# A change to a kernel

A Trainium2 kernel in raw Bass. Each change is traced through the code before it is run; then its result is given, and at the end why.

## The inputs

The reference program's inputs, by name, type and shape:

~~~text
L0_attn_a_x: float32 [4, 1024, 256]
L0_attn_a_kernel: float32 [3, 16, 256, 64]
L0_attn_a_WO: float32 [1, 1024, 256]
L0_attn_b_w_down_q: float32 [128, 256]
L0_attn_b_w_down_kv: float32 [128, 256]
L0_attn_b_w_up_q: float32 [1024, 128]
L0_attn_b_w_up_k: float32 [1024, 128]
L0_attn_b_w_up_v: float32 [1024, 128]
L0_attn_b_w_out: float32 [256, 1024]
L0_attn_b_ln_scale: float32 [256]
L0_attn_b_ln_bias: float32 [256]
L0_ffn_w1: float32 [256, 1024]
L0_ffn_b1: float32 [1024]
L0_ffn_w2: float32 [1024, 256]
L0_ffn_b2: float32 [256]
~~~

## The kernel

This version passes the check below. Parts that the changes do not touch are left out, as marked.

~~~python
from contextlib import ExitStack
import numpy as np
import concourse.bass as bass
from concourse import mybir
F32 = mybir.dt.float32
F32R = mybir.dt.float32r
ACT = mybir.ActivationFunctionType
ALU = mybir.AluOpType
AX_X = mybir.AxisListType.X
P = 128
B, S, E = 4, 1024, 256
H, D = 16, 64
FF = 1024
TILES = B * S // P
BLOCK = 512
BLOCKS = B * S // BLOCK
BT = BLOCK // P
EC = E // P
FC = FF // P
KT = S // P
HALVES = S // BLOCK
EPS = 1e-5
PAIRS = H // 2
NPAIR = B * PAIRS
STEPS = 2 * KT
NSTEP = NPAIR * STEPS
GQ = 2
GW = GQ * P
GS = 2 * GQ
PG = STEPS // GS
NGROUP = NPAIR * PG
BODIES = NPAIR // 2
PRING = 4
NM = 4
T_LAG, PV_LAG, O_LAG, WO_LAG = 2, 6, 10, 12
assert B % 2 == 0 and PAIRS % 2 == 0 and PG == 4 and GS == 4
class Chain:
    def __init__(self, eng, sem):
        self.eng, self.sem, self.n = eng, sem, 0
# ... lines 40 to 46 left out
def live(t, per_body, c, total):
    return not isinstance(t, int) or 0 <= per_body * t + c < total
def wait_for(eng, sem, t, per_body, c):
    wait(eng, sem, t * per_body + c)
def tile_of(tensor, index, count=1):
    return tensor[:, bass.ds(index, count), :].rearrange("p a b -> p (a b)")
def pool_round(pool, hi, src, zero):
    return pool.tensor_tensor(hi, src, zero[:].to_broadcast(list(src.shape)), ALU.add)
def split3(w_hi, w_lo):
    return (w_hi, 0), (w_lo, 0), (w_hi, 1)
class BlockNorm:
    def __init__(self, nc, ctx, name, consts):
        sb = lambda n, shape: ctx.enter_context(nc.sbuf_tensor(f"{name}_{n}", shape, F32))
        sem = lambda n: ctx.enter_context(nc.semaphore(f"{name}_{n}"))
        self.consts = consts
        self.parts = sb("parts", [P, BT, 2, 3])
        self.both, self.diff, self.sq = sb("both", [P, BT, 3]), sb("diff", [P, BT]), sb("sq", [P, BT])
        self.var = sb("var", [P, BT])
        self.ve, self.rstd, self.shift = sb("ve", [P, BT]), sb("rstd", [P, BT]), sb("shift", [P, BT])
        self.s_stats, self.s_rstd, self.s_shift = sem("s_stats"), sem("s_rstd"), sem("s_shift")
        self.s_var = sem("s_var")
# ... lines 68 to 81 left out
        zero, eps, minus_half = self.consts
# ... lines 83 to 93 left out
def run_bodies(eng, window, bodies, ahead):
    if ahead:
        window(eng, -1, 1)
    for u in range(2):
        window(eng, 0, u)
    with eng.Fori(1, bodies - 1) as t:
        for u in range(2):
            window(eng, t, u)
    for u in range(2):
        window(eng, bodies - 1, u)
    window(eng, bodies, 0)
# ... lines 105 to 113 left out
def features_a(nc, x_in, x, ident, consts, scratch):
    with ExitStack() as ctx:
        sb = lambda n, shape, dt=F32: ctx.enter_context(nc.sbuf_tensor(f"fa_{n}", shape, dt))
        sem = lambda n: ctx.enter_context(nc.semaphore(f"fa_{n}"))
        norm = BlockNorm(nc, ctx, "fa_n", consts)
        h = sb("h", [P, 2, BT, E])
        hT = sb("hT", [P, 2, 2 * EC, BLOCK], F32R)
        ps = ctx.enter_context(nc.psum_tensor("fa_ps", [P, 2, EC, BLOCK], F32))
# ... lines 122 to 141 left out
        def pool_window(pool, t, u):
            if live(t, 2, u, BLOCKS):
                norm.power(pool, t, u)
        def pe_window(pe, t, u):
            if live(t, 2, u, BLOCKS):
                wait_for(pe, s_h, t, 2 * (BT + 1), (BT + 1) * (u + 1))
                wait_for(pe, s_lo, t, 2 * EC, EC * (u - 1))
                transpose_block(pe, ps[:, u, :, :], h[:, u, :, :], ident, s_t)
        def act_window(act, t, u):
            if live(t, 2, u, BLOCKS):
                wait_for(act, s_out[u], t, 16, 0)
                for k in range(EC):
                    wait_for(act, s_t, t, 2 * EC, EC * u + k + 1)
                    act.activation(hT[:, u, 2 * k, :], ps[:, u, k, :], ACT.Copy).then_inc(s_hi, 1)
# ... lines 156 to 165 left out
        def _(sp):
            run_bodies(sp, sp_window, BLOCKS // 2, False)
            for s in s_out:
                sp.wait_ge(s, 16 * BLOCKS // 2)
        @block.gpsimd
        def _(pool):
            run_bodies(pool, pool_window, BLOCKS // 2, False)
        @block.vector
        def _(dve):
            run_bodies(dve, dve_window, BLOCKS // 2, False)
        @block.scalar
        def _(act):
            run_bodies(act, act_window, BLOCKS // 2, False)
        @block.tensor
        def _(pe):
            run_bodies(pe, pe_window, BLOCKS // 2, False)
def ffn(nc, name, x, ident, consts, w1, b1, w2, b2, out=None, inner=None):
    with ExitStack() as ctx:
        sb = lambda n, shape, dt=F32: ctx.enter_context(nc.sbuf_tensor(f"{name}_{n}", shape, dt))
        psum = lambda n, shape: ctx.enter_context(nc.psum_tensor(f"{name}_{n}", shape, F32))
        sem = lambda n: ctx.enter_context(nc.semaphore(f"{name}_{n}"))
        LAG, GR = 3, 4
        CHUNKS = BLOCKS * FC
# ... lines 189 to 193 left out
        hT = sb("hT", [P, 2, 2 * EC, BLOCK], F32R)
# ... lines 195 to 198 left out
        py = psum("py", [P, BT, BLOCK])
# ... lines 200 to 383 left out
        def _(sp):
            for src, dst in ((w1.rearrange("(c p) f -> p c f", p=P), w1r), (w2.rearrange("(c p) f -> p c f", p=P), w2r),
                             (b1, b1s), (b2.partition_broadcast(P), b2s)):
                sp.dma_start(dst[:], src).then_inc(s_w, 16)
            if inner is not None:
                sp.dma_start(wdr[:], w_down).then_inc(s_wd, 16)
                sp.dma_start(affine[:], ln_affine).then_inc(s_wd, 16)
            run_bodies(sp, sp_window, BLOCKS // 2, True)
            if out is not None:
                sp.wait_ge(s_res, 16 * BLOCKS)
            if inner is not None:
                sp_window(sp, BLOCKS // 2, 1)
                sp.wait_ge(s_out, 16 * BLOCKS)
# ... lines 397 to 400 left out
        def _(pool):
            pool.wait_ge(s_w, 64)
            if inner is not None:
                flat = lambda w: w[:].rearrange("p a b c -> p (a b c)")
                pool.wait_ge(s_wd, 32)
                pool_round(pool, flat(wdh), wdr[:], consts[0]).then_inc(s_wds, 1)
                pool.wait_ge(s_wds, 1)
                pool.tensor_tensor(flat(wdl), wdr[:], flat(wdh).bitcast(F32), ALU.subtract).then_inc(s_wds, 1)
            run_bodies(pool, pool_window, BLOCKS // 2, True)
        @block.scalar
        def _(act):
            act.wait_ge(s_w, 64)
            for hi, raw in ((w1h, w1r), (w2h, w2r)):
                for a, b in zip(halves(hi), halves(raw)):
                    act.activation(a, b, ACT.Copy).then_inc(s_whi, 1)
            if inner is not None:
                act.wait_ge(s_wd, 32)
            run_bodies(act, act_window, BLOCKS // 2, True)
            if inner is not None:
                act_window(act, BLOCKS // 2, 1)
        @block.vector
        def _(dve):
            dve.wait_ge(s_w, 64)
            n = 0
            for hi, lo, raw in ((w1h, w1l, w1r), (w2h, w2l, w2r)):
                for a, b, c in zip(halves(lo), halves(raw), halves(hi)):
                    n += 1
                    dve.wait_ge(s_whi, n)
                    dve.tensor_tensor(a, b, c.bitcast(F32), ALU.subtract).then_inc(s_wlo, 1)
            run_bodies(dve, dve_window, BLOCKS // 2, True)
            if inner is not None:
                dve_window(dve, BLOCKS // 2, 1)
        @block.tensor
        def _(pe):
            pe.wait_ge(s_wlo, 4)
            if inner is not None:
                pe.wait_ge(s_wds, 2)
            run_bodies(pe, pe_window, BLOCKS // 2, True)
            if inner is not None:
                pe_window(pe, BLOCKS // 2, 1)
def attention(nc, name, x, ident, zero, scratch, w_qkv, w_out, scale, rope):
    with ExitStack() as ctx:
        sb = lambda n, shape, dt=F32: ctx.enter_context(nc.sbuf_tensor(f"{name}_{n}", shape, dt))
        psum = lambda n, shape: ctx.enter_context(nc.psum_tensor(f"{name}_{n}", shape, F32))
        sem = lambda n: ctx.enter_context(nc.semaphore(f"{name}_{n}"))
        WC = w_qkv.shape[2]
        NQ = 8 if rope is not None else 4
        if rope is not None:
            unit_steps = {1: 0, 2: 1, 3: 2, 5: 3, 6: 4, 7: 5, 9: 6, 10: 7}
            v_steps = {11: 0, 13: 1}
            convert_steps = {3: 0, 6: 1, 8: 2, 11: 3}
        else:
            unit_steps = {1: 0, 2: 1, 3: 2, 5: 3}
            v_steps = {6: 0, 7: 1}
            convert_steps = {1: 0, 2: 1, 3: 2, 5: 3}
        hT = sb("hT", [P, 4, S], F32R)
        wraw, woraw = sb("wraw", [P, WC]), sb("woraw", [P, E])
        wh, wl = sb("wh", [P, 2, WC], F32R), sb("wl", [P, 2, WC], F32R)
        woh, wol = sb("woh", [P, 2, E], F32R), sb("wol", [P, 2, E], F32R)
        nat_h, nat_l = sb("nat_h", [P, 2, BLOCK], F32R), sb("nat_l", [P, 2, BLOCK], F32R)
        q_h = sb("q_h", [P, 2, 2, S], F32R)
        q_l = sb("q_l", [P, 2, 2, S], F32R)
        k_s = sb("k_s", [P, 2, 2, S], F32R)
        v = sb("v", [P, 2, KT, P])
        p = sb("p", [P, PRING, S])
        pT = sb("pT", [P, 2, 2, KT, GW])
        nmax = sb("nmax", [P, NM])
        rsum, rinv = sb("rsum", [P, 2 * GS]), sb("rinv", [P, 2 * GS])
        r_sb = sb("r_sb", [P, GW])
        o_sb = sb("o_sb", [P, 2, GW])
        o_h, o_l = sb("o_h", [P, 2, GW], F32R), sb("o_l", [P, 2, GW], F32R)
        if rope is not None:
            cos_t, sin_t = sb("cos_t", [P, S]), sb("sin_t", [P, S])
            rot_a, rot_b, rot = sb("rot_a", [P, BLOCK]), sb("rot_b", [P, BLOCK]), sb("rot", [P, BLOCK])
        ps_s = psum("ps_s", [P, 2, S])
        ps_t = psum("ps_t", [P, 2, 4, P])
        ps_o = psum("ps_o", [P, 2 * GW])
        ps_m = psum("ps_m", [P, BLOCK])
        s_ht, s_raw, s_rawo = sem("s_ht"), sem("s_raw"), sem("s_rawo")
        s_rope = sem("s_rope")
        s_wsplit, s_wosplit = sem("s_wsplit"), sem("s_wosplit")
        s_proj, s_rot, s_rr, s_nat = sem("s_proj"), sem("s_rot"), sem("s_rr"), sem("s_nat")
        s_vp, s_v = sem("s_vp"), sem("s_v")
        s_stack = [sem("s_stack0"), sem("s_stack1")]
        s_scores, s_max, s_exp, s_tr, s_tev = (sem(n) for n in ("s_scores", "s_max", "s_exp", "s_tr", "s_tev"))
        s_recip, s_pv, s_rc, s_oev, s_osplit = (sem(n) for n in ("s_recip", "s_pv", "s_rc", "s_oev", "s_osplit"))
        s_wo, s_x = sem("s_wo"), sem("s_x")
        QD, KD = 8, 4
        SD = 16 * (QD + KD)
        def users(t, u):
            for s in range(STEPS):
                c = STEPS * u + s
                if s % GS == 0:
                    g = (c - WO_LAG) // GS
                    if live(t, 2 * PG, g, NGROUP):
                        yield s, (s_x, 2 * PG, g + 1)
                elif s in unit_steps and live(t, 2, u + 1, NPAIR):
                    j = unit_steps[s]
                    if rope is not None:
                        yield s, (s_rot, 2 * NQ, NQ * (u + 1) + j + 1)
                    else:
                        yield s, (s_nat, 2 * 8, 8 * (u + 1) + 2 * j + 2)
                elif s in v_steps and live(t, 2, u + 1, NPAIR):
                    yield s, (s_v, 2 * 2, 2 * (u + 1) + v_steps[s] + 1)
        def wait_ps_m(pe, t, u, s):
            last = None
            for at, (sm, per_body, c) in users(t, u):
                if at >= s:
                    break
                last = (sm, per_body, c)
            if last is None:
                tt, uu = (t, 0) if u == 1 else (t - 1, 1)
                for at, (sm, per_body, c) in users(tt, uu):
                    last = (sm, per_body, c if u == 1 else c - per_body)
            if last is not None:
                wait_for(pe, last[0], t, last[1], last[2])
        def scores(pe, t, c):
            par, buf, cc = (c // STEPS) % 2, c % 2, c % STEPS
            head, qt = (cc % GS) // GQ, GQ * (cc // GS) + cc % GQ
            if cc == 0:
                pair = c // STEPS
                for s in s_stack:
                    wait_for(pe, s, t, 2 * SD, SD * (pair + 1))
            wait_for(pe, s_exp, t, 2 * STEPS, c - 1)
            cols = slice(qt * P, (qt + 1) * P)
            for first, q in ((True, q_h), (False, q_l)):
                for kh in range(HALVES):
                    keys = slice(kh * BLOCK, (kh + 1) * BLOCK)
                    mm = pe.matmul(ps_s[:, buf, keys], q[:, par, head, cols], k_s[:, par, head, keys],
                                   start=first, stop=not first)
            mm.then_inc(s_scores, 1)
        def transposes(pe, t, c):
            wait_for(pe, s_exp, t, 2 * STEPS, c + 1)
            for h in range(2):
                wait_for(pe, s_tev, t, 4 * STEPS, 2 * c + h - 1)
                for k in range(4):
                    kt = 4 * h + k
                    mm = pe.transpose(ps_t[:, h, k, :], p[:, c % PRING, kt * P:(kt + 1) * P], ident[:])
                mm.then_inc(s_tr, 1)
        def pv(pe, t, g, j):
            par = (g // PG) % 2
            if j == 0:
                wait_for(pe, s_tev, t, 4 * STEPS, 2 * GS * (g + 1))
                wait_for(pe, s_oev, t, 2 * PG, g)
                wait_for(pe, s_v, t, 4, 2 * (g // PG + 1))
            for kt in range(2 * j, 2 * j + 2):
                for head in range(2):
                    rows = slice(D * head, D * (head + 1))
                    pe.matmul(ps_o[rows, 0:GW], v[:, par, kt, rows], pT[:, g % 2, head, kt, :],
                              start=kt == 0, stop=kt == KT - 1)
            if j == GS - 1:
                wait_for(pe, s_recip, t, 2 * PG, g + 1)
                for qi in range(GQ):
                    for head in range(2):
                        i = GS * (g % 2) + GQ * head + qi
                        mm = pe.matmul(ps_o[D * head:D * (head + 1), GW + qi * P:GW + (qi + 1) * P],
                                       rinv[:, i:i + 1].to_broadcast([P, D]), ident[:], start=True, stop=True)
                mm.then_inc(s_pv, 1)
        def out_project(pe, t, u, s, g):
            wait_for(pe, s_osplit, t, 4 * PG, 2 * g + 2)
            wait_for(pe, s_wosplit, t, 4, 2 * (g // PG + 1))
            wait_ps_m(pe, t, u, s)
            par = (g // PG) % 2
            for qi in range(GQ):
                rows = slice(qi * P, (qi + 1) * P)
                for n, (o, w) in enumerate(((o_h, woh), (o_h, wol), (o_l, woh))):
                    mm = pe.matmul(ps_m[:, qi * E:(qi + 1) * E], o[:, g % 2, rows], w[:, par, :],
                                   start=n == 0, stop=n == 2)
            mm.then_inc(s_wo, 1)
        def project_qk(pe, t, u, s, j):
            pair = u + 1
            if j == 0:
                wait_for(pe, s_ht, t, 16, 16 * (pair // 2 + 1))
                wait_for(pe, s_wsplit, t, 4, 2 * (pair + 1))
            wait_ps_m(pe, t, u, s)
# ... lines 576 to 584 left out
            for n, (wb, fb, w, f) in enumerate(prods):
                mm = pe.matmul(ps_m[:, :], w[:, par, wb * P:(wb + 1) * P], hT[:, fb + f, cols],
                               start=n == 0, stop=n == len(prods) - 1)
            mm.then_inc(s_proj, 1)
        def project_v(pe, t, u, s, half):
            wait_ps_m(pe, t, u, s)
            par = (u + 1) % 2
            blocks = [(4, 2)] if rope is not None else [(4 + c, 2 * c) for c in range(EC)]
            prods = [(wb, fb, w, f) for wb, fb in blocks for w, f in ((wh, 0), (wh, 1), (wl, 0))]
            for i in range(4):
                kt = 4 * half + i
                for n, (wb, fb, w, f) in enumerate(prods):
                    mm = pe.matmul(ps_m[:, i * P:(i + 1) * P], hT[:, fb + f, kt * P:(kt + 1) * P],
                                   w[:, par, wb * P:(wb + 1) * P], start=n == 0, stop=n == len(prods) - 1)
            mm.then_inc(s_vp, 1)
        def pe_window(pe, t, u):
            for s in range(STEPS):
                c = STEPS * u + s
                if live(t, 2 * STEPS, c, NSTEP):
                    scores(pe, t, c)
                if live(t, 2 * STEPS, c - T_LAG, NSTEP):
                    transposes(pe, t, c - T_LAG)
                g = (c - WO_LAG) // GS
                if s % GS == 0 and live(t, 2 * PG, g, NGROUP):
                    out_project(pe, t, u, s, g)
                if s in unit_steps and live(t, 2, u + 1, NPAIR):
                    project_qk(pe, t, u, s, unit_steps[s])
                if s in v_steps and live(t, 2, u + 1, NPAIR):
                    project_v(pe, t, u, s, v_steps[s])
                g, j = (c - PV_LAG) // GS, (c - PV_LAG) % GS
                if live(t, 2 * PG, g, NGROUP):
                    pv(pe, t, g, j)
        def convert(dve, t, u, jj, src):
            pair, which, half = u + 1, jj // 2, jj % 2
            wait_for(dve, s_stack[half], t, 2 * SD, SD * pair + (16 * QD if which else 0))
            mul = scale if which == 0 else 1.0
            dve.tensor_scalar(nat_h[:, half, :], src, mul, None, ALU.mult).then_inc(s_nat, 1)
            wait_for(dve, s_nat, t, 16, 8 * pair + 2 * jj + 1)
            dve.scalar_tensor_tensor(nat_l[:, half, :], src, mul, nat_h[:, half, :].bitcast(F32),
                                     ALU.mult, ALU.subtract).then_inc(s_nat, 1)
        def dve_window(dve, t, u):
            for s in range(STEPS):
                c = STEPS * u + s
                g = (c - O_LAG) // GS
                if c % GS == O_LAG % GS and live(t, 2 * PG, g, NGROUP):
                    wait_for(dve, s_pv, t, 2 * PG, g + 1)
                    wait_for(dve, s_oev, t, 2 * PG, g)
                    dve.tensor_copy(r_sb[:], ps_o[:, GW:2 * GW]).then_inc(s_rc, 1)
                    wait_for(dve, s_rc, t, 2 * PG, g + 1)
                    wait_for(dve, s_osplit, t, 4 * PG, 2 * (g - 1))
                    dve.tensor_tensor(o_sb[:, g % 2, :], ps_o[:, 0:GW], r_sb[:], ALU.mult).then_inc(s_oev, 1)
                if live(t, 2 * STEPS, c, NSTEP):
                    wait_for(dve, s_scores, t, 2 * STEPS, c + 1)
                    dve.reduce_max(nmax[:, c % NM:c % NM + 1], ps_s[:, c % 2, :], AX_X,
                                   negate=True).then_inc(s_max, 1)
                g = (c - PV_LAG) // GS
                if c % GS == PV_LAG % GS and live(t, 2 * PG, g, NGROUP):
                    wait_for(dve, s_exp, t, 2 * STEPS, GS * (g + 1))
                    sl = slice(GS * (g % 2), GS * (g % 2) + GS)
                    dve.reciprocal(rinv[:, sl], rsum[:, sl]).then_inc(s_recip, 1)
                if s in convert_steps and rope is not None and live(t, 2, u + 1, NPAIR):
                    jj = convert_steps[s]
                    wait_for(dve, s_rr, t, 8, 4 * (u + 1) + jj + 1)
                    convert(dve, t, u, jj, rot[:])
                if s in unit_steps and live(t, 2, u + 1, NPAIR):
                    j = unit_steps[s]
                    wait_for(dve, s_proj, t, 2 * NQ, NQ * (u + 1) + j + 1)
                    if rope is None:
                        convert(dve, t, u, j, ps_m[:, :])
                    else:
                        half, variant = (j // 2) % 2, j % 2
                        wait_for(dve, s_rr, t, 8, 4 * (u + 1) + j // 2)
                        cols = slice(half * BLOCK, (half + 1) * BLOCK)
                        dve.tensor_tensor((rot_b if variant else rot_a)[:], ps_m[:, :],
                                          (sin_t if variant else cos_t)[:, cols], ALU.mult).then_inc(s_rot, 1)
                if s in v_steps and live(t, 2, u + 1, NPAIR):
                    half = v_steps[s]
                    wait_for(dve, s_vp, t, 4, 2 * (u + 1) + half + 1)
                    wait_for(dve, s_pv, t, 2 * PG, PG * u)
                    dve.tensor_copy(v[:, (u + 1) % 2, 4 * half:4 * half + 4, :],
                                    ps_m[:, :].rearrange("p (a b) -> p a b", b=P)).then_inc(s_v, 1)
                g = (c - WO_LAG) // GS
                if s % GS == 0 and live(t, 2 * PG, g, NGROUP):
                    wait_for(dve, s_wo, t, 2 * PG, g + 1)
                    body = t if g >= 0 else t - 1
                    tile = (body // (PAIRS // 2)) * KT + GQ * (g % PG)
                    xs = tile_of(x, tile, GQ)
                    dve.tensor_tensor(xs, xs, ps_m[:, :], ALU.add).then_inc(s_x, 1)
        def act_window(act, t, u):
            for s in range(STEPS):
                c = STEPS * u + s
                b = c - T_LAG
                if live(t, 2 * STEPS, b, NSTEP):
                    g, head, qi = b // GS, (b % GS) // GQ, b % GQ
                    for h in range(2):
                        wait_for(act, s_tr, t, 4 * STEPS, 2 * b + h + 1)
                        if b % GS == 0 and h == 0:
                            wait_for(act, s_pv, t, 2 * PG, g - 1)
                        act.activation(pT[:, g % 2, head, 4 * h:4 * h + 4, qi * P:(qi + 1) * P],
                                       ps_t[:, h, :, :], ACT.Copy).then_inc(s_tev, 1)
                if live(t, 2 * STEPS, c, NSTEP):
                    wait_for(act, s_max, t, 2 * STEPS, c + 1)
                    wait_for(act, s_tr, t, 4 * STEPS, 2 * (c - PRING) + 2)
                    act.activation(p[:, c % PRING, :], ps_s[:, c % 2, :], ACT.Exp,
                                   bias=nmax[:, c % NM:c % NM + 1],
                                   accum_out=rsum[:, c % (2 * GS):c % (2 * GS) + 1]).then_inc(s_exp, 1)
        def split_qkv(pool, t, par, pair):
            wait_for(pool, s_raw, t, 32, 16 * (pair + 1))
            wait_for(pool, s_vp, t, 4, 2 * (pair - 1))
            pool_round(pool, wh[:, par, :], wraw[:], zero).then_inc(s_wsplit, 1)
            wait_for(pool, s_wsplit, t, 4, 2 * pair + 1)
            pool.tensor_tensor(wl[:, par, :], wraw[:], wh[:, par, :].bitcast(F32),
                               ALU.subtract).then_inc(s_wsplit, 1)
        def pool_window(pool, t, u):
            for s in range(STEPS):
                c = STEPS * u + s
                g = (c - O_LAG) // GS
                if c % GS == O_LAG % GS and live(t, 2 * PG, g, NGROUP):
                    wait_for(pool, s_oev, t, 2 * PG, g + 1)
                    wait_for(pool, s_wo, t, 2 * PG, g - 1)
                    pool_round(pool, o_h[:, g % 2, :], o_sb[:, g % 2, :], zero).then_inc(s_osplit, 1)
                    wait_for(pool, s_osplit, t, 4 * PG, 2 * g + 1)
                    pool.tensor_tensor(o_l[:, g % 2, :], o_sb[:, g % 2, :], o_h[:, g % 2, :].bitcast(F32),
                                       ALU.subtract).then_inc(s_osplit, 1)
                if rope is not None and s in unit_steps and unit_steps[s] % 2 and live(t, 2, u + 1, NPAIR):
                    jj = unit_steps[s] // 2
                    wait_for(pool, s_rot, t, 2 * NQ, NQ * (u + 1) + 2 * jj + 2)
                    wait_for(pool, s_nat, t, 16, 8 * (u + 1) + 2 * jj)
                    pool.tensor_tensor(rot[:], rot_a[:], rot_b[:], ALU.add).then_inc(s_rr, 1)
                if s == 3 and live(t, 2, u + 2, NPAIR):
                    split_qkv(pool, t, u, u + 2)
                if s == 11 and live(t, 2, u + 1, NPAIR):
                    pair = u + 1
                    wait_for(pool, s_rawo, t, 32, 16 * (pair + 1))
                    wait_for(pool, s_wo, t, 2 * PG, PG * (pair - 1))
                    pool_round(pool, woh[:, pair % 2, :], woraw[:], zero).then_inc(s_wosplit, 1)
                    wait_for(pool, s_wosplit, t, 4, 2 * pair + 1)
                    pool.tensor_tensor(wol[:, pair % 2, :], woraw[:], woh[:, pair % 2, :].bitcast(F32),
                                       ALU.subtract).then_inc(s_wosplit, 1)
        def pair_of_batch(t, pair):
            return ((t + pair // 2) % (PAIRS // 2)) * 2 + pair % 2
        def sp_window(sp, t, u):
            if live(t, 2, u + 2, NPAIR):
                source = pair_of_batch(t, u + 2)
                wait_for(sp, s_wsplit, t, 4, 2 * (u + 2))
                sp.dma_start(wraw[:], w_qkv[source]).then_inc(s_raw, 16)
            if live(t, 2, u + 1, NPAIR):
                pair = u + 1
                par = pair % 2
                source = pair_of_batch(t, pair)
                wait_for(sp, s_wosplit, t, 4, 2 * pair)
                sp.dma_start(woraw[:], w_out[source]).then_inc(s_rawo, 16)
                for jj in range(4):
                    which, half = jj // 2, jj % 2
                    cols = slice(half * BLOCK, (half + 1) * BLOCK)
                    wait_for(sp, s_nat, t, 16, 8 * pair + 2 * jj + 2)
                    parts = [(q_h, nat_h, nat_h), (q_l, nat_l, nat_l)] if which == 0 else [(k_s, nat_h, nat_l)]
                    for dst, top, bottom in parts:
                        for head in range(2):
                            rows = slice(D * head, D * (head + 1))
                            for r, src in ((0, top), (D, bottom)):
                                sp.dma_start(dst[r:r + D, par, head, cols].bitcast(F32),
                                             src[rows, half, :].bitcast(F32)).then_inc(s_stack[half], 16)
            if u == 0 and live(t, 1, 1, BODIES):
                source = (t + 1) // (PAIRS // 2)
                wait_for(sp, s_vp, t, 4, 2 * 2)
                sp.dma_start(hT[:].bitcast(F32), scratch[source].bitcast(F32)).then_inc(s_ht, 16)
        block = ctx.enter_context(nc.Block())
        @block.sync
        def _(sp):
            sp.dma_start(hT[:].bitcast(F32), scratch[0].bitcast(F32)).then_inc(s_ht, 16)
            sp.dma_start(wraw[:], w_qkv[0]).then_inc(s_raw, 16)
            if rope is not None:
                sp.dma_start(cos_t[:], rope[0]).then_inc(s_rope, 16)
                sp.dma_start(sin_t[:], rope[1]).then_inc(s_rope, 16)
            run_bodies(sp, sp_window, BODIES, True)
        @block.gpsimd
        def _(pool):
            split_qkv(pool, 0, 0, 0)
            run_bodies(pool, pool_window, BODIES, True)
        @block.vector
        def _(dve):
            if rope is not None:
                dve.wait_ge(s_rope, 32)
            run_bodies(dve, dve_window, BODIES, True)
        @block.scalar
        def _(act):
            run_bodies(act, act_window, BODIES, True)
        @block.tensor
        def _(pe):
            run_bodies(pe, pe_window, BODIES, True)
def hybrid_stack(nc, x_in, wa_qkv, wa_out, wb_down, ln_affine, wb_qkv, wb_out, rope, w1, b1, w2, b2, out):
    feat_a = nc.dram_tensor("feat_a", [B, P, 4, S], F32R).ap()
    feat_b = nc.dram_tensor("feat_b", [B, P, 4, S], F32R).ap()
    with ExitStack() as ctx:
        x = ctx.enter_context(nc.sbuf_tensor("x", [P, TILES, E], F32))
        ident = ctx.enter_context(nc.sbuf_tensor("ident", [P, P], F32))
        zero, eps, minus_half = (ctx.enter_context(nc.sbuf_tensor(n, [P, 1], F32))
                                 for n in ("zero", "eps", "minus_half"))
        s_id = ctx.enter_context(nc.semaphore("s_id"))
        with nc.Block() as block:
            @block.gpsimd
            def _(pool):
                pool.memset(ident[:], 0.0).then_inc(s_id, 1)
                pool.wait_ge(s_id, 1)
                pool.affine_select(out=ident[:], in_=ident[:], compare_op=ALU.not_equal, fill=1.0, base=0,
                                   pattern=[[-1, P]], channel_multiplier=1).then_inc(s_id, 1)
                for tile, value in ((zero, 0.0), (eps, EPS), (minus_half, -0.5)):
                    pool.memset(tile[:], value).then_inc(s_id, 1)
                pool.wait_ge(s_id, 5)
        consts = (zero, eps, minus_half)
        features_a(nc, x_in, x, ident, consts, feat_a)
        attention(nc, "a", x, ident, zero, feat_a, wa_qkv, wa_out, 1.0 / (D * D * H), None)
        ffn(nc, "f1", x, ident, consts, w1, b1, w2, b2, inner=(wb_down, ln_affine, feat_b))
        attention(nc, "b", x, ident, zero, feat_b, wb_qkv, wb_out, 1.0 / D ** 0.5, rope)
        ffn(nc, "f2", x, ident, consts, w1, b1, w2, b2, out=out)
def rope_tables():
    inv_freq = 1.0 / 10000.0 ** (np.arange(0, D, 2, dtype=np.float32) / D)
    freqs = np.outer(np.arange(S, dtype=np.float32), inv_freq)
    cos = np.concatenate([np.cos(freqs), np.cos(freqs)], -1)[:, ::2]
    sin = np.concatenate([np.sin(freqs), np.sin(freqs)], -1)[:, ::2]
    rows = np.arange(P)
    sign = np.where(rows % 2 == 0, -1.0, 1.0).astype(np.float32)
    pick = (rows % D) // 2
    return np.ascontiguousarray(np.stack([cos.T[pick], sin.T[pick] * sign[:, None]]).astype(np.float32))
def kernel(**inputs):
    import concourse.bacc as bacc
    from concourse.bass_utils import run_bass_kernel_spmd
    g = {k: np.asarray(v) for k, v in inputs.items()}
    ka = g["L0_attn_a_kernel"].reshape(3, PAIRS, 2, EC, P, D)
    wa_qkv = ka.transpose(1, 4, 0, 3, 2, 5).reshape(PAIRS, P, 3 * EC * P)
    wa_out = g["L0_attn_a_WO"][0].reshape(D, PAIRS, 2, E).transpose(1, 2, 0, 3).reshape(PAIRS, P, E)
    up = {n: g["L0_attn_b_w_up_" + n].reshape(PAIRS, P, P) for n in "qkv"}
    partner = np.arange(P) ^ 1
    blocks = [up["q"], up["q"][:, partner], up["k"], up["k"][:, partner], up["v"]]
    wb_qkv = np.stack(blocks, 1).transpose(0, 3, 1, 2).reshape(PAIRS, P, 5 * P)
    wb_out = g["L0_attn_b_w_out"].T.reshape(PAIRS, P, E)
    down = np.stack([g["L0_attn_b_w_down_q"], g["L0_attn_b_w_down_kv"]])
    wb_down = down.reshape(2, P, EC, P).transpose(3, 2, 0, 1).reshape(P, EC * 2 * P)
    ln_affine = np.stack([g["L0_attn_b_ln_scale"], g["L0_attn_b_ln_bias"]]).reshape(2 * EC, P).T
    arrays = {
        "x_in": g["L0_attn_a_x"].reshape(B * S, E), "wa_qkv": wa_qkv, "wa_out": wa_out,
        "wb_down": wb_down, "ln_affine": ln_affine, "wb_qkv": wb_qkv, "wb_out": wb_out,
        "rope": rope_tables(), "w1": g["L0_ffn_w1"], "b1": g["L0_ffn_b1"].reshape(FC, P).T,
        "w2": g["L0_ffn_w2"], "b2": g["L0_ffn_b2"],
    }
    arrays = {k: np.ascontiguousarray(a) for k, a in arrays.items()}
    nc = bacc.Bacc("TRN2", target_bir_lowering=False, num_devices=1)
    aps = {k: nc.dram_tensor(k, a.shape, mybir.dt.from_np(a.dtype), kind="ExternalInput").ap()
           for k, a in arrays.items()}
    out = nc.dram_tensor("out", (B * S, E), F32, kind="ExternalOutput").ap()
    hybrid_stack(nc, out=out, **aps)
# ... lines 837 to 839 left out
~~~

## The check

Each version is built for the chip and then run in the instruction-level simulator with its race detector on. The run must end, and the outputs must be finite and agree with the reference within bounds. A version can fail by a data race, a semaphore race, a deadlock, NaN or inf, wrong values, a read of memory that it has not written, or a refusal by the build. The simulator fills memory that was never written with NaN and refuses most reads of bytes that still belong to an earlier tile.

## Change 1, to the kernel above

~~~diff
--- before.py
+++ after.py
@@ -32,7 +32,7 @@
 BODIES = NPAIR // 2
 PRING = 4
 NM = 4
-T_LAG, PV_LAG, O_LAG, WO_LAG = 2, 6, 10, 12
+N_LAG, T_LAG, PV_LAG, O_LAG, WO_LAG = 2, 3, 7, 11, 12
 assert B % 2 == 0 and PAIRS % 2 == 0 and PG == 4 and GS == 4
 class Chain:
     def __init__(self, eng, sem):
@@ -438,55 +438,58 @@
             run_bodies(pe, pe_window, BLOCKS // 2, True)
             if inner is not None:
                 pe_window(pe, BLOCKS // 2, 1)
-def attention(nc, name, x, ident, zero, scratch, w_qkv, w_out, scale, rope):
+def attention(nc, name, x, ident, zero, scratch, w_qk, w_v, w_out, scale, rope):
     with ExitStack() as ctx:
         sb = lambda n, shape, dt=F32: ctx.enter_context(nc.sbuf_tensor(f"{name}_{n}", shape, dt))
         psum = lambda n, shape: ctx.enter_context(nc.psum_tensor(f"{name}_{n}", shape, F32))
         sem = lambda n: ctx.enter_context(nc.semaphore(f"{name}_{n}"))
-        WC = w_qkv.shape[2]
+        WC, VC = w_qk.shape[2], w_v.shape[2]
+        VW = 2 * P
         NQ = 8 if rope is not None else 4
         if rope is not None:
             unit_steps = {1: 0, 2: 1, 3: 2, 5: 3, 6: 4, 7: 5, 9: 6, 10: 7}
-            v_steps = {11: 0, 13: 1}
+            v_steps = {11: 0, 13: 1, 14: 2, 15: 3}
             convert_steps = {3: 0, 6: 1, 8: 2, 11: 3}
         else:
             unit_steps = {1: 0, 2: 1, 3: 2, 5: 3}
-            v_steps = {6: 0, 7: 1}
+            v_steps = {7: 0, 9: 1, 10: 2, 11: 3}
             convert_steps = {1: 0, 2: 1, 3: 2, 5: 3}
         hT = sb("hT", [P, 4, S], F32R)
         wraw, woraw = sb("wraw", [P, WC]), sb("woraw", [P, E])
         wh, wl = sb("wh", [P, 2, WC], F32R), sb("wl", [P, 2, WC], F32R)
+        wvraw, wvh, wvl = sb("wvraw", [P, VC]), sb("wvh", [P, VC], F32R), sb("wvl", [P, VC], F32R)
         woh, wol = sb("woh", [P, 2, E], F32R), sb("wol", [P, 2, E], F32R)
         nat_h, nat_l = sb("nat_h", [P, 2, BLOCK], F32R), sb("nat_l", [P, 2, BLOCK], F32R)
         q_h = sb("q_h", [P, 2, 2, S], F32R)
         q_l = sb("q_l", [P, 2, 2, S], F32R)
         k_s = sb("k_s", [P, 2, 2, S], F32R)
         v = sb("v", [P, 2, KT, P])
+        v_next = sb("v_next", [P, KT, P])
         p = sb("p", [P, PRING, S])
         pT = sb("pT", [P, 2, 2, KT, GW])
         nmax = sb("nmax", [P, NM])
-        rsum, rinv = sb("rsum", [P, 2 * GS]), sb("rinv", [P, 2 * GS])
-        r_sb = sb("r_sb", [P, GW])
-        o_sb = sb("o_sb", [P, 2, GW])
+        rsum, rinv = sb("rsum", [P, NM]), sb("rinv", [P, NM])
         o_h, o_l = sb("o_h", [P, 2, GW], F32R), sb("o_l", [P, 2, GW], F32R)
         if rope is not None:
             cos_t, sin_t = sb("cos_t", [P, S]), sb("sin_t", [P, S])
             rot_a, rot_b, rot = sb("rot_a", [P, BLOCK]), sb("rot_b", [P, BLOCK]), sb("rot", [P, BLOCK])
         ps_s = psum("ps_s", [P, 2, S])
         ps_t = psum("ps_t", [P, 2, 4, P])
-        ps_o = psum("ps_o", [P, 2 * GW])
+        ps_o = psum("ps_o", [P, 2, GW])
         ps_m = psum("ps_m", [P, BLOCK])
         s_ht, s_raw, s_rawo = sem("s_ht"), sem("s_raw"), sem("s_rawo")
         s_rope = sem("s_rope")
         s_wsplit, s_wosplit = sem("s_wsplit"), sem("s_wosplit")
         s_proj, s_rot, s_rr, s_nat = sem("s_proj"), sem("s_rot"), sem("s_rr"), sem("s_nat")
-        s_vp, s_v = sem("s_vp"), sem("s_v")
+        s_rawv, s_wvsplit = sem("s_rawv"), sem("s_wvsplit")
+        s_vp, s_v, s_vmove = sem("s_vp"), sem("s_v"), sem("s_vmove")
         s_stack = [sem("s_stack0"), sem("s_stack1")]
         s_scores, s_max, s_exp, s_tr, s_tev = (sem(n) for n in ("s_scores", "s_max", "s_exp", "s_tr", "s_tev"))
-        s_recip, s_pv, s_rc, s_oev, s_osplit = (sem(n) for n in ("s_recip", "s_pv", "s_rc", "s_oev", "s_osplit"))
+        s_recip, s_norm, s_pv, s_oh, s_ol = (sem(n) for n in ("s_recip", "s_norm", "s_pv", "s_oh", "s_ol"))
         s_wo, s_x = sem("s_wo"), sem("s_x")
         QD, KD = 8, 4
         SD = 16 * (QD + KD)
+        VMOVE = 8
         def users(t, u):
             for s in range(STEPS):
                 c = STEPS * u + s
@@ -500,8 +503,8 @@
                         yield s, (s_rot, 2 * NQ, NQ * (u + 1) + j + 1)
                     else:
                         yield s, (s_nat, 2 * 8, 8 * (u + 1) + 2 * j + 2)
-                elif s in v_steps and live(t, 2, u + 1, NPAIR):
-                    yield s, (s_v, 2 * 2, 2 * (u + 1) + v_steps[s] + 1)
+                elif u == 1 and s in v_steps and live(t, 1, 1, BODIES):
+                    yield s, (s_v, 8, 8 + 2 * v_steps[s] + 2)
         def wait_ps_m(pe, t, u, s):
             last = None
             for at, (sm, per_body, c) in users(t, u):
@@ -530,7 +533,7 @@
                                    start=first, stop=not first)
             mm.then_inc(s_scores, 1)
         def transposes(pe, t, c):
-            wait_for(pe, s_exp, t, 2 * STEPS, c + 1)
+            wait_for(pe, s_norm, t, 2 * STEPS, c + 1)
             for h in range(2):
                 wait_for(pe, s_tev, t, 4 * STEPS, 2 * c + h - 1)
                 for k in range(4):
@@ -538,26 +541,23 @@
                     mm = pe.transpose(ps_t[:, h, k, :], p[:, c % PRING, kt * P:(kt + 1) * P], ident[:])
                 mm.then_inc(s_tr, 1)
         def pv(pe, t, g, j):
-            par = (g // PG) % 2
+            pair = g // PG
             if j == 0:
                 wait_for(pe, s_tev, t, 4 * STEPS, 2 * GS * (g + 1))
-                wait_for(pe, s_oev, t, 2 * PG, g)
-                wait_for(pe, s_v, t, 4, 2 * (g // PG + 1))
+                wait_for(pe, s_ol, t, 2 * PG, g - 1)
+                if pair % 2 == 0:
+                    wait_for(pe, s_v, t, 8, 8 * (pair // 2 + 1))
+                else:
+                    wait_for(pe, s_vmove, t, 1, pair // 2 + 1)
             for kt in range(2 * j, 2 * j + 2):
                 for head in range(2):
                     rows = slice(D * head, D * (head + 1))
-                    pe.matmul(ps_o[rows, 0:GW], v[:, par, kt, rows], pT[:, g % 2, head, kt, :],
-                              start=kt == 0, stop=kt == KT - 1)
+                    mm = pe.matmul(ps_o[rows, g % 2, :], v[:, pair % 2, kt, rows], pT[:, g % 2, head, kt, :],
+                                   start=kt == 0, stop=kt == KT - 1)
             if j == GS - 1:
-                wait_for(pe, s_recip, t, 2 * PG, g + 1)
-                for qi in range(GQ):
-                    for head in range(2):
-                        i = GS * (g % 2) + GQ * head + qi
-                        mm = pe.matmul(ps_o[D * head:D * (head + 1), GW + qi * P:GW + (qi + 1) * P],
-                                       rinv[:, i:i + 1].to_broadcast([P, D]), ident[:], start=True, stop=True)
                 mm.then_inc(s_pv, 1)
         def out_project(pe, t, u, s, g):
-            wait_for(pe, s_osplit, t, 4 * PG, 2 * g + 2)
+            wait_for(pe, s_ol, t, 2 * PG, g + 1)
             wait_for(pe, s_wosplit, t, 4, 2 * (g // PG + 1))
             wait_ps_m(pe, t, u, s)
             par = (g // PG) % 2
@@ -586,16 +586,17 @@
                 mm = pe.matmul(ps_m[:, :], w[:, par, wb * P:(wb + 1) * P], hT[:, fb + f, cols],
                                start=n == 0, stop=n == len(prods) - 1)
             mm.then_inc(s_proj, 1)
-        def project_v(pe, t, u, s, half):
+        def project_v(pe, t, u, s, j):
+            if j == 0:
+                wait_for(pe, s_wvsplit, t, 2, 2 * 2)
             wait_ps_m(pe, t, u, s)
-            par = (u + 1) % 2
-            blocks = [(4, 2)] if rope is not None else [(4 + c, 2 * c) for c in range(EC)]
-            prods = [(wb, fb, w, f) for wb, fb in blocks for w, f in ((wh, 0), (wh, 1), (wl, 0))]
-            for i in range(4):
-                kt = 4 * half + i
+            blocks = [(0, 2)] if rope is not None else [(c, 2 * c) for c in range(EC)]
+            prods = [(wb, fb, w, f) for wb, fb in blocks for w, f in ((wvh, 0), (wvh, 1), (wvl, 0))]
+            for i in range(2):
+                kt = 2 * j + i
                 for n, (wb, fb, w, f) in enumerate(prods):
-                    mm = pe.matmul(ps_m[:, i * P:(i + 1) * P], hT[:, fb + f, kt * P:(kt + 1) * P],
-                                   w[:, par, wb * P:(wb + 1) * P], start=n == 0, stop=n == len(prods) - 1)
+                    mm = pe.matmul(ps_m[:, i * VW:(i + 1) * VW], hT[:, fb + f, kt * P:(kt + 1) * P],
+                                   w[:, wb * VW:(wb + 1) * VW], start=n == 0, stop=n == len(prods) - 1)
             mm.then_inc(s_vp, 1)
         def pe_window(pe, t, u):
             for s in range(STEPS):
@@ -609,7 +610,7 @@
                     out_project(pe, t, u, s, g)
                 if s in unit_steps and live(t, 2, u + 1, NPAIR):
                     project_qk(pe, t, u, s, unit_steps[s])
-                if s in v_steps and live(t, 2, u + 1, NPAIR):
+                if u == 1 and s in v_steps and live(t, 1, 1, BODIES):
                     project_v(pe, t, u, s, v_steps[s])
                 g, j = (c - PV_LAG) // GS, (c - PV_LAG) % GS
                 if live(t, 2 * PG, g, NGROUP):
@@ -625,23 +626,28 @@
         def dve_window(dve, t, u):
             for s in range(STEPS):
                 c = STEPS * u + s
-                g = (c - O_LAG) // GS
-                if c % GS == O_LAG % GS and live(t, 2 * PG, g, NGROUP):
-                    wait_for(dve, s_pv, t, 2 * PG, g + 1)
-                    wait_for(dve, s_oev, t, 2 * PG, g)
-                    dve.tensor_copy(r_sb[:], ps_o[:, GW:2 * GW]).then_inc(s_rc, 1)
-                    wait_for(dve, s_rc, t, 2 * PG, g + 1)
-                    wait_for(dve, s_osplit, t, 4 * PG, 2 * (g - 1))
-                    dve.tensor_tensor(o_sb[:, g % 2, :], ps_o[:, 0:GW], r_sb[:], ALU.mult).then_inc(s_oev, 1)
+                n = c - N_LAG
+                if live(t, 2 * STEPS, n, NSTEP):
+                    wait_for(dve, s_exp, t, 2 * STEPS, n + 1)
+                    wait_for(dve, s_norm, t, 2 * STEPS, n - NM + 1)
+                    dve.reciprocal(rinv[:, n % NM:n % NM + 1], rsum[:, n % NM:n % NM + 1]).then_inc(s_recip, 1)
                 if live(t, 2 * STEPS, c, NSTEP):
                     wait_for(dve, s_scores, t, 2 * STEPS, c + 1)
                     dve.reduce_max(nmax[:, c % NM:c % NM + 1], ps_s[:, c % 2, :], AX_X,
                                    negate=True).then_inc(s_max, 1)
-                g = (c - PV_LAG) // GS
-                if c % GS == PV_LAG % GS and live(t, 2 * PG, g, NGROUP):
-                    wait_for(dve, s_exp, t, 2 * STEPS, GS * (g + 1))
-                    sl = slice(GS * (g % 2), GS * (g % 2) + GS)
-                    dve.reciprocal(rinv[:, sl], rsum[:, sl]).then_inc(s_recip, 1)
+                if live(t, 2 * STEPS, n, NSTEP):
+                    wait_for(dve, s_recip, t, 2 * STEPS, n + 1)
+                    dve.tensor_scalar(p[:, n % PRING, :], p[:, n % PRING, :], rinv[:, n % NM:n % NM + 1], None,
+                                      ALU.mult).then_inc(s_norm, 1)
+                g = (c - O_LAG) // GS
+                if c % GS == O_LAG % GS and live(t, 2 * PG, g, NGROUP):
+                    wait_for(dve, s_oh, t, 2 * PG, g + 1)
+                    dve.tensor_tensor(o_l[:, g % 2, :], ps_o[:, g % 2, :], o_h[:, g % 2, :].bitcast(F32),
+                                      ALU.subtract).then_inc(s_ol, 1)
+                if u == 0 and s == VMOVE and live(t, 1, 0, BODIES):
+                    wait_for(dve, s_pv, t, 2 * PG, 0)
+                    wait_for(dve, s_v, t, 8, 8)
+                    dve.tensor_copy(v[:, 1, :, :], v_next[:]).then_inc(s_vmove, 1)
                 if s in convert_steps and rope is not None and live(t, 2, u + 1, NPAIR):
                     jj = convert_steps[s]
                     wait_for(dve, s_rr, t, 8, 4 * (u + 1) + jj + 1)
@@ -657,12 +663,14 @@
                         cols = slice(half * BLOCK, (half + 1) * BLOCK)
                         dve.tensor_tensor((rot_b if variant else rot_a)[:], ps_m[:, :],
                                           (sin_t if variant else cos_t)[:, cols], ALU.mult).then_inc(s_rot, 1)
-                if s in v_steps and live(t, 2, u + 1, NPAIR):
-                    half = v_steps[s]
-                    wait_for(dve, s_vp, t, 4, 2 * (u + 1) + half + 1)
-                    wait_for(dve, s_pv, t, 2 * PG, PG * u)
-                    dve.tensor_copy(v[:, (u + 1) % 2, 4 * half:4 * half + 4, :],
-                                    ps_m[:, :].rearrange("p (a b) -> p a b", b=P)).then_inc(s_v, 1)
+                if u == 1 and s in v_steps and live(t, 1, 1, BODIES):
+                    j = v_steps[s]
+                    wait_for(dve, s_vp, t, 4, 4 + j + 1)
+                    src = ps_m[:, :].rearrange("p (a b) -> p a b", b=VW)
+                    wait_for(dve, s_pv, t, 2 * PG, PG)
+                    dve.tensor_copy(v[:, 0, 2 * j:2 * j + 2, :], src[:, :, 0:P]).then_inc(s_v, 1)
+                    wait_for(dve, s_vmove, t, 1, 1)
+                    dve.tensor_copy(v_next[:, 2 * j:2 * j + 2, :], src[:, :, P:VW]).then_inc(s_v, 1)
                 g = (c - WO_LAG) // GS
                 if s % GS == 0 and live(t, 2 * PG, g, NGROUP):
                     wait_for(dve, s_wo, t, 2 * PG, g + 1)
@@ -673,6 +681,11 @@
         def act_window(act, t, u):
             for s in range(STEPS):
                 c = STEPS * u + s
+                g = (c - O_LAG) // GS
+                if c % GS == O_LAG % GS and live(t, 2 * PG, g, NGROUP):
+                    wait_for(act, s_pv, t, 2 * PG, g + 1)
+                    wait_for(act, s_wo, t, 2 * PG, g - 1)
+                    act.activation(o_h[:, g % 2, :], ps_o[:, g % 2, :], ACT.Copy).then_inc(s_oh, 1)
                 b = c - T_LAG
                 if live(t, 2 * STEPS, b, NSTEP):
                     g, head, qi = b // GS, (b % GS) // GQ, b % GQ
@@ -687,32 +700,32 @@
                     wait_for(act, s_tr, t, 4 * STEPS, 2 * (c - PRING) + 2)
                     act.activation(p[:, c % PRING, :], ps_s[:, c % 2, :], ACT.Exp,
                                    bias=nmax[:, c % NM:c % NM + 1],
-                                   accum_out=rsum[:, c % (2 * GS):c % (2 * GS) + 1]).then_inc(s_exp, 1)
-        def split_qkv(pool, t, par, pair):
+                                   accum_out=rsum[:, c % NM:c % NM + 1]).then_inc(s_exp, 1)
+        def split_qk(pool, t, par, pair):
             wait_for(pool, s_raw, t, 32, 16 * (pair + 1))
-            wait_for(pool, s_vp, t, 4, 2 * (pair - 1))
+            wait_for(pool, s_proj, t, 2 * NQ, NQ * (pair - 1))
             pool_round(pool, wh[:, par, :], wraw[:], zero).then_inc(s_wsplit, 1)
             wait_for(pool, s_wsplit, t, 4, 2 * pair + 1)
             pool.tensor_tensor(wl[:, par, :], wraw[:], wh[:, par, :].bitcast(F32),
                                ALU.subtract).then_inc(s_wsplit, 1)
+        def split_v(pool, t, body):
+            wait_for(pool, s_rawv, t, 16, 16 * (body + 1))
+            wait_for(pool, s_vp, t, 4, 4 * body)
+            pool_round(pool, wvh[:], wvraw[:], zero).then_inc(s_wvsplit, 1)
+            wait_for(pool, s_wvsplit, t, 2, 2 * body + 1)
+            pool.tensor_tensor(wvl[:], wvraw[:], wvh[:].bitcast(F32), ALU.subtract).then_inc(s_wvsplit, 1)
         def pool_window(pool, t, u):
             for s in range(STEPS):
                 c = STEPS * u + s
-                g = (c - O_LAG) // GS
-                if c % GS == O_LAG % GS and live(t, 2 * PG, g, NGROUP):
-                    wait_for(pool, s_oev, t, 2 * PG, g + 1)
-                    wait_for(pool, s_wo, t, 2 * PG, g - 1)
-                    pool_round(pool, o_h[:, g % 2, :], o_sb[:, g % 2, :], zero).then_inc(s_osplit, 1)
-                    wait_for(pool, s_osplit, t, 4 * PG, 2 * g + 1)
-                    pool.tensor_tensor(o_l[:, g % 2, :], o_sb[:, g % 2, :], o_h[:, g % 2, :].bitcast(F32),
-                                       ALU.subtract).then_inc(s_osplit, 1)
                 if rope is not None and s in unit_steps and unit_steps[s] % 2 and live(t, 2, u + 1, NPAIR):
                     jj = unit_steps[s] // 2
                     wait_for(pool, s_rot, t, 2 * NQ, NQ * (u + 1) + 2 * jj + 2)
                     wait_for(pool, s_nat, t, 16, 8 * (u + 1) + 2 * jj)
                     pool.tensor_tensor(rot[:], rot_a[:], rot_b[:], ALU.add).then_inc(s_rr, 1)
+                if s == 7 and u == 0 and live(t, 1, 1, BODIES):
+                    split_v(pool, t, 1)
                 if s == 3 and live(t, 2, u + 2, NPAIR):
-                    split_qkv(pool, t, u, u + 2)
+                    split_qk(pool, t, u, u + 2)
                 if s == 11 and live(t, 2, u + 1, NPAIR):
                     pair = u + 1
                     wait_for(pool, s_rawo, t, 32, 16 * (pair + 1))
@@ -727,7 +740,7 @@
             if live(t, 2, u + 2, NPAIR):
                 source = pair_of_batch(t, u + 2)
                 wait_for(sp, s_wsplit, t, 4, 2 * (u + 2))
-                sp.dma_start(wraw[:], w_qkv[source]).then_inc(s_raw, 16)
+                sp.dma_start(wraw[:], w_qk[source]).then_inc(s_raw, 16)
             if live(t, 2, u + 1, NPAIR):
                 pair = u + 1
                 par = pair % 2
@@ -746,21 +759,25 @@
                                 sp.dma_start(dst[r:r + D, par, head, cols].bitcast(F32),
                                              src[rows, half, :].bitcast(F32)).then_inc(s_stack[half], 16)
             if u == 0 and live(t, 1, 1, BODIES):
+                wait_for(sp, s_wvsplit, t, 2, 2)
+                sp.dma_start(wvraw[:], w_v[(t + 1) % (PAIRS // 2)]).then_inc(s_rawv, 16)
                 source = (t + 1) // (PAIRS // 2)
-                wait_for(sp, s_vp, t, 4, 2 * 2)
+                wait_for(sp, s_proj, t, 2 * NQ, 2 * NQ)
                 sp.dma_start(hT[:].bitcast(F32), scratch[source].bitcast(F32)).then_inc(s_ht, 16)
         block = ctx.enter_context(nc.Block())
         @block.sync
         def _(sp):
             sp.dma_start(hT[:].bitcast(F32), scratch[0].bitcast(F32)).then_inc(s_ht, 16)
-            sp.dma_start(wraw[:], w_qkv[0]).then_inc(s_raw, 16)
+            sp.dma_start(wraw[:], w_qk[0]).then_inc(s_raw, 16)
+            sp.dma_start(wvraw[:], w_v[0]).then_inc(s_rawv, 16)
             if rope is not None:
                 sp.dma_start(cos_t[:], rope[0]).then_inc(s_rope, 16)
                 sp.dma_start(sin_t[:], rope[1]).then_inc(s_rope, 16)
             run_bodies(sp, sp_window, BODIES, True)
         @block.gpsimd
         def _(pool):
-            split_qkv(pool, 0, 0, 0)
+            split_qk(pool, 0, 0, 0)
+            split_v(pool, 0, 0)
             run_bodies(pool, pool_window, BODIES, True)
         @block.vector
         def _(dve):
@@ -773,7 +790,7 @@
         @block.tensor
         def _(pe):
             run_bodies(pe, pe_window, BODIES, True)
-def hybrid_stack(nc, x_in, wa_qkv, wa_out, wb_down, ln_affine, wb_qkv, wb_out, rope, w1, b1, w2, b2, out):
+def hybrid_stack(nc, x_in, wa_qk, wa_v, wa_out, wb_down, ln_affine, wb_qk, wb_v, wb_out, rope, w1, b1, w2, b2, out):
     feat_a = nc.dram_tensor("feat_a", [B, P, 4, S], F32R).ap()
     feat_b = nc.dram_tensor("feat_b", [B, P, 4, S], F32R).ap()
     with ExitStack() as ctx:
@@ -794,9 +811,9 @@
                 pool.wait_ge(s_id, 5)
         consts = (zero, eps, minus_half)
         features_a(nc, x_in, x, ident, consts, feat_a)
-        attention(nc, "a", x, ident, zero, feat_a, wa_qkv, wa_out, 1.0 / (D * D * H), None)
+        attention(nc, "a", x, ident, zero, feat_a, wa_qk, wa_v, wa_out, 1.0 / (D * D * H), None)
         ffn(nc, "f1", x, ident, consts, w1, b1, w2, b2, inner=(wb_down, ln_affine, feat_b))
-        attention(nc, "b", x, ident, zero, feat_b, wb_qkv, wb_out, 1.0 / D ** 0.5, rope)
+        attention(nc, "b", x, ident, zero, feat_b, wb_qk, wb_v, wb_out, 1.0 / D ** 0.5, rope)
         ffn(nc, "f2", x, ident, consts, w1, b1, w2, b2, out=out)
 def rope_tables():
     inv_freq = 1.0 / 10000.0 ** (np.arange(0, D, 2, dtype=np.float32) / D)
@@ -812,19 +829,21 @@
     from concourse.bass_utils import run_bass_kernel_spmd
     g = {k: np.asarray(v) for k, v in inputs.items()}
     ka = g["L0_attn_a_kernel"].reshape(3, PAIRS, 2, EC, P, D)
-    wa_qkv = ka.transpose(1, 4, 0, 3, 2, 5).reshape(PAIRS, P, 3 * EC * P)
+    wa_qk = ka[:2].transpose(1, 4, 0, 3, 2, 5).reshape(PAIRS, P, 2 * EC * P)
+    wa_v = ka[2].reshape(PAIRS // 2, 4, EC, P, D).transpose(0, 3, 2, 1, 4).reshape(PAIRS // 2, P, EC * 2 * P)
     wa_out = g["L0_attn_a_WO"][0].reshape(D, PAIRS, 2, E).transpose(1, 2, 0, 3).reshape(PAIRS, P, E)
     up = {n: g["L0_attn_b_w_up_" + n].reshape(PAIRS, P, P) for n in "qkv"}
     partner = np.arange(P) ^ 1
-    blocks = [up["q"], up["q"][:, partner], up["k"], up["k"][:, partner], up["v"]]
-    wb_qkv = np.stack(blocks, 1).transpose(0, 3, 1, 2).reshape(PAIRS, P, 5 * P)
+    blocks = [up["q"], up["q"][:, partner], up["k"], up["k"][:, partner]]
+    wb_qk = np.stack(blocks, 1).transpose(0, 3, 1, 2).reshape(PAIRS, P, 4 * P)
+    wb_v = up["v"].reshape(PAIRS // 2, 2 * P, P).transpose(0, 2, 1)
     wb_out = g["L0_attn_b_w_out"].T.reshape(PAIRS, P, E)
     down = np.stack([g["L0_attn_b_w_down_q"], g["L0_attn_b_w_down_kv"]])
     wb_down = down.reshape(2, P, EC, P).transpose(3, 2, 0, 1).reshape(P, EC * 2 * P)
     ln_affine = np.stack([g["L0_attn_b_ln_scale"], g["L0_attn_b_ln_bias"]]).reshape(2 * EC, P).T
     arrays = {
-        "x_in": g["L0_attn_a_x"].reshape(B * S, E), "wa_qkv": wa_qkv, "wa_out": wa_out,
-        "wb_down": wb_down, "ln_affine": ln_affine, "wb_qkv": wb_qkv, "wb_out": wb_out,
+        "x_in": g["L0_attn_a_x"].reshape(B * S, E), "wa_qk": wa_qk, "wa_v": wa_v, "wa_out": wa_out,
+        "wb_down": wb_down, "ln_affine": ln_affine, "wb_qk": wb_qk, "wb_v": wb_v, "wb_out": wb_out,
         "rope": rope_tables(), "w1": g["L0_ffn_w1"], "b1": g["L0_ffn_b1"].reshape(FC, P).T,
         "w2": g["L0_ffn_w2"], "b2": g["L0_ffn_b2"],
     }
~~~

### Trace

1. The hunks in order.
- Constants: `N_LAG` = 2 is new; T, PV and O lags become 3, 7, 11; `WO_LAG` stays 12.
- Attention setup: `w_qkv` becomes `w_qk` and `w_v`; new `v_steps`; new `wvraw/wvh/wvl/v_next`; `rsum/rinv` shrink to NM; `r_sb/o_sb` go; `ps_o` becomes `[P, 2, GW]`; new semaphores `s_rawv, s_wvsplit, s_vmove, s_norm, s_oh, s_ol`.
- `users`: V projections only at u == 1, counted by `s_v`, 8 per body.
- PE: transposes wait `s_norm`; `pv` uses `ps_o[rows, g % 2, :]` and drops the rinv matmuls; `project_v` has four units.
- DVE: per-step reciprocal and scaling of `p`, `o_l` from PSUM, the `v_next` move, two V copies per unit.
- ACT: `o_h` copied from PSUM.
- Pool: `split_qk`, `split_v` at `s == 7`, `u == 0`; output split removed.
- SP: `w_v` load, and hT reload waiting `s_proj`.
- Host: weight repacking.

2. Softmax ring. Does scaling `p` in place meet another user? `exp(n)` writes `p[n%4]`; DVE waits `s_exp` n+1 before the reciprocal and then scales. `transposes(n)` waits `s_norm` n+1. `exp(n+4)` waits `s_tr` 2n+2. For n = 0, 17 and the last, write, scale, read and rewrite are chained. `rsum[n%4]` is rewritten by `exp(n+4)`, also behind that chain. `rinv[n%4]` waits `s_norm` n-3, which is the scaling of n-4. `nmax[c%4]` is rewritten after `s_exp` c-1, past `exp(c-4)`. `wait_for(dve, s_recip, t, 2 * STEPS, n + 1)` covers the same-engine read of the new reciprocal. Closed.

3. Progress of that ring. DVE step c needs `exp(c-2)`, then runs reduce_max(c), then norm(c-2). PE step c does scores(c), then transposes(c-3), whose norm came at DVE step c-1. ACT step c evacuates b = c-3, then runs exp(c), needing transposes(c-4) from PE step c-1. No cycle here.

4. PV and output. `pv(g,0)` is at c = 4g+7, after evacuation of b = 4g+3 at ACT step 4g+6. `s_pv` rises at 4g+10. ACT copies `o_h` at 4g+11 and DVE makes `o_l` after `s_oh`. `out_project` at 4g+12 waits `s_ol` g+1. Reuse of `o_h[g%2]` waits `s_wo` g-1, and `o_l` inherits that through `s_oh`. The bytes are ordered.

5. Banks of `ps_o`. `[P, 2, GW]` in F32 is 2 * 256 * 4 = 2048 bytes. `ps_s` takes 8192 bytes, `ps_t` 4096 and `ps_m` 2048; the sum is 16384, all eight banks. So both slots of `ps_o` share a single bank. Is `pv(g+1,0)`, at PE step 4g+11, held behind the reads of slot g? Its wait is `s_ol` (g+1)-1 = g, so only group g-1 is finished. Its `s_tev` wait of 8(g+2) is met by ACT's evacuation at 4g+10, ahead of the `o_h` copy at 4g+11. Nothing orders those first matmuls against ACT's or DVE's reads of `ps_o[:, g % 2, :]`. The Trainium skill's PSUM page says that TensorE writing and another engine reading one bank and quadrant at the same time is a collision even on disjoint columns. From j = 1 on, `out_project(g)` at 4g+12 has waited `s_ol` g+1. The exposed span is therefore four matmuls per group, and whether they overlap in time depends on the schedule. This stays open as a possible fault, present already in attention a.

6. Accumulation bits. `start=kt == 0` for g+1 clears bits over the bank, but group g has issued its last matmul by then. The two heads write different quadrants. Values survive; closed.

7. V buffers. `v[:,0]` is rewritten in window (t,1) after `s_pv` 8t+4. PE reaches that at `pv(3,3)`, c = 22, u = 1, s = 6, before V step 7 (or 11 with rope). `v_next` is rewritten after `s_vmove` t+1. The move in window (t,0), s = 8, waits `s_pv` 8t: the previous body's last group ends at c = 7*4+10 = 38, which is s = 6 of this window. It also waits `s_v` 8t+8, filled in window (t-1,1). First trip: window (-1,1) writes the body 0 values. Odd pairs wait `s_vmove`. Closed.

8. hT reload. It waits `s_proj` 2NQ(t+1), the last Q/K unit of pair 1, issued at u = 0. V units for this body were issued in (t-1,1), earlier on PE, and the TensorE page says matmuls complete in program order. Closed.

9. Split of Q/K weights. `split_qk` at s = 3 waits `s_proj` NQ(u+1) after 2NQ*t, the projections of the pair that last used `wh[:, par]`. Its raw DMA is issued at the top of the same SP window. Closed.

10. `split_v`: who supplies `wvraw` at t = 0? The prologue load brings `s_rawv` to 16 and `split_v(pool, 0, 0)` uses it. In window (0,0), s = 7, `split_v(pool, t, 1)` waits `s_rawv` >= 32. The only second load is in `sp_window` at `u == 0`, after the `for jj in range(4)` loop. With pair = 1 that loop waits `s_nat` for 10, 12, 14 and 16. Does reaching 16 need Pool beyond s = 7?

11. Without rope (attention a): DVE converts at s = 1, 2, 3, 5 straight from `ps_m`, with no Pool result from this window. `s_nat` reaches 16, SP issues the load, and Pool goes on. No hang there.

12. With rope (attention b): `convert_steps` has 11: 3, and that convert waits `wait_for(dve, s_rr, t, 8, 4 * (u + 1) + jj + 1)` = 8. `s_rr` rises only from Pool's `rot` add at odd units: s = 2, 5, 7, 10 for jj = 0 to 3. The first three in window (0,0) bring it from 4 to 7. At s = 7 Pool adds jj = 2 and then enters `split_v`, since that `if` follows in the same pass. The add for jj = 3 sits at s = 10, behind it in Pool's own stream.

13. The cycle is written out. Pool at s = 7 waits for `s_rawv` 32. SP cannot issue that load until `s_nat` is 16. `s_nat` stands at 14 at most, because DVE's fourth convert needs `s_rr` 8. `s_rr` 8 needs Pool at s = 10. Could window (-1,1) have issued the load? No: the block requires `u == 0`. `live(0, 1, 1, BODIES)` is true, since BODIES is 16. Every line of the cycle is printed apart from the body of `wait`, whose threshold `t * per_body + c` is printed in `wait_for`. The hang does not depend on timing.

14. New operands. ACT and DVE read `ps_o` in PSUM; Pool touches only SBUF. The `o_l` op has one PSUM input. `wa_v` packs `(c, 4 heads, D)` as 256 columns per chunk, matching `wb * VW`; `wb_v` is `[4, 128, 256]`. These close. Left-out parts of `project_qk` and `wait` are not judged.

15. Weighing. The shared `ps_o` bank is met earlier, in attention a, but only as a possible overlap between an early matmul and a read. The wait cycle in attention b, body 0, is certain on every schedule. It ranks first: the forecast is that the run stops with Pool, SP and DVE waiting on each other, with a bank conflict as the alternative.

Verdict before the run: it deadlocks (chance of passing: 3 in 100).

### Result

The version failed with a data race.

~~~text
PsumBankConflict: PSUM bank conflict (core 0): PE WRITE(a_ps_o) and the earlier Activation READ(a_ps_o) both use PSUM bank 6, partitions 0-31, and nothing orders them: the earlier instruction is Activation instruction #44 and engine PE is only synchronized with Activation instructions through #42.
Prior Instruction I-2173 : ACT Activation wait:S[a_s_pv]>=1 out=[dt.float32r@a_o_h_set:[[512, 128], [1, 256]]] in=[dt.float32@a_ps_o_set:[[512, 128], [1, 256]], 0, 1, 0] func=ActivationFunctionType.Copy  update:S[a_s_oh]++1
Current Instruction I-3385 :  PE Matmult wait:S[a_s_v]>=8 out=[dt.float32@a_ps_o_set+256:[[512, 64], [1, 256]]] in=[dt.float32@a_pT_set+4096:[[8192, 128], [1, 256]], dt.float32@a_v_set:[[2048, 128], [1, 64]]] start_tensor_calc=True stop_tensor_calc=False tile_size=(128, 64) tile_position=(0, 0) 
~~~

## Trying a fix

Step 5 found it: Activation #44 reads group 0's slot, while the PE write at offset 256 is `pv(1, 0)`, whose `s_ol` wait is 0. It must require g. Steps 10 to 13's `split_v` cycle is mended too, by moving Pool's call past step 10.

~~~diff
--- before.py
+++ after.py
@@ -545,5 +545,5 @@
             if j == 0:
                 wait_for(pe, s_tev, t, 4 * STEPS, 2 * GS * (g + 1))
-                wait_for(pe, s_ol, t, 2 * PG, g - 1)
+                wait_for(pe, s_ol, t, 2 * PG, g)
                 if pair % 2 == 0:
                     wait_for(pe, s_v, t, 8, 8 * (pair // 2 + 1))
@@ -723,5 +723,5 @@
                     wait_for(pool, s_nat, t, 16, 8 * (u + 1) + 2 * jj)
                     pool.tensor_tensor(rot[:], rot_a[:], rot_b[:], ALU.add).then_inc(s_rr, 1)
-                if s == 7 and u == 0 and live(t, 1, 1, BODIES):
+                if s == 12 and u == 0 and live(t, 1, 1, BODIES):
                     split_v(pool, t, 1)
                 if s == 3 and live(t, 2, u + 2, NPAIR):
~~~

`s_ol` g puts both reads of group g-1 before any write of group g. DVE reaches that `o_l` at step 4g+7 needing only `scores`, which PE issues before `pv`, so no cycle arises. At Pool step 12 all four `rot` adds are issued and SP can load `wvraw`; its first reader comes in window u = 1. The remaining risk is a later fault in rope attention, which the first run never reached. Chance of passing: 86 in 100.

The patched version passed the check.

The run confirms that both hunks together pass; neither was tested alone, and nothing was run on a chip. The patch cures the fault and gives up overlapping the first four matmuls of a group with the previous group's reads. "needing only `scores`" is false: DVE also needs `s_exp` 4g+6 and `s_oh` g. Both rest on PE work that is issued before `pv(g, 0)`, so there is still no cycle. "its first reader comes in window u = 1" fits `wvl`; Pool reads `wvraw` and `wvh` at u = 0. By the printed waits, moving the load before the `jj` loop would also break the cycle.

## Why change 1 failed

The Trainium skill's PSUM page asks for accesses by different engines to be ordered by bank and quadrant, not by address. Before the change, `wait_for(pe, s_oev, t, 2 * PG, g)` held each group behind the last read of the one before. The second fault's rule: no load may queue behind a wait that needs later work of its consumer. Overlap on a chip can give status 1004 and wrong read data, by the same page.

The trace in hindsight. Step 15 went wrong by ranking: "only as a possible overlap between an early matmul and a read". Step 5 had the pair, bank and weak threshold right, yet left the fault dependent on the schedule. It assumed that the check needs overlap in time. The run shows that the check fails on a missing order, and the printed waits show that this order is missing whatever the schedule. It occurs from group 1 of attention a, ahead of attention b.

Steps 10 to 13 recount correctly. The first run stopped before it could show that second fault, and no run had it alone. The patched version lacks it, since Pool now enters `split_v` after its `rot` add of s = 10.

To carry over. When a PSUM accumulator is split into two slots and its reuse wait relaxed by one group, compute whether both slots share a bank and its 32-partition quadrants; if they do, the next group's first matmul there must still wait for every read of the previous group. Rank a missing order by which kernel phase meets it first, not by whether the accesses are likely to overlap.
